# First layer norm's statistics re-divided into five turns through shared tables, with start-up gate spreading and weight splitting re-ordered

A Trainium2 kernel in raw Bass, reviewed for correctness before it was run.

## The reference

~~~python
import numpy as np
import jax
import jax.numpy as jnp
def _softmax(x, axis=-1):
    return jax.nn.softmax(x, axis=axis)
def _gelu(x):
    return jax.nn.gelu(x, approximate=True)
def _silu(x):
    return jax.nn.silu(x)
def _sigmoid(x):
    return jax.nn.sigmoid(x)
def _layernorm(x, axis=-1, eps=1e-05):
    m = jnp.mean(x, axis=axis, keepdims=True)
    v = jnp.var(x, axis=axis, keepdims=True)
    return (x - m) / jnp.sqrt(v + eps)
def _scatter_add(tgt, idx, src, axis=0):
    return tgt.at[idx].add(src)
def _segment_sum(src, seg, n):
    return jax.ops.segment_sum(src, seg, n)
kernel_name = 'mk_flamingo_gated_d1_seqx_r8_f64d92'
def setup_inputs(seed: int=0):
    np.random.seed(seed)
    _w = jnp.asarray
    def _rec_inputs():
        import jax
        import jax.numpy as jnp
        _rk = jax.random.key(seed)
        x = 7.22e-05 + 1 * jax.random.normal(jax.random.fold_in(_rk, 1), (32, 128, 128), jnp.float32)
        _lenS = 128 - jax.random.randint(jax.random.fold_in(_rk, 7), (32,), 0, max(1, 128 // 4) + 1, jnp.int32)
        _lenS2 = 128 - jax.random.randint(jax.random.fold_in(_rk, 8), (32,), 0, max(1, 128 // 4) + 1, jnp.int32)
        itok_S_0_31 = jax.random.randint(jax.random.fold_in(_rk, 11), (128,), 0, 32, jnp.int32)
        _ctx_1024P = jax.random.normal(jax.random.fold_in(_rk, 12), (32, 16, 128), jnp.float32)
        _ctx_1024c = jax.random.dirichlet(jax.random.fold_in(_rk, 512), 0.3 * jnp.ones((16,), jnp.float32), (32, 128))
        _ctx_1024t = jnp.einsum('bsk,bkd->bsd', _ctx_1024c, _ctx_1024P)
        _ctx_1024t = _ctx_1024t * jax.lax.rsqrt(jnp.mean(jnp.square(_ctx_1024t)) + 1e-12) * 0.953939
        ctx_1024 = 0.000121155 + 1.00018 * (_ctx_1024t + 0.3 * jax.random.normal(jax.random.fold_in(_rk, 612), (32, 128, 128), jnp.float32))
        _g = jax.random.normal(jax.random.fold_in(_rk, 9001), (2, 1), jnp.float32)
        _g = jnp.sign(_g) * jnp.maximum(jnp.abs(_g), 1.0) + (_g == 0) * 1.0
        g_xattn = _g[0]
        g_ffn = _g[1]
        return (x, itok_S_0_31, ctx_1024, g_xattn, g_ffn)
    x, itok_S_0_31, ctx_1024, g_xattn, g_ffn = _rec_inputs()
    def _L0_xattn_setup():
        import jax, jax.numpy as jnp
        import numpy as np
        NUM_LAYERS = 32
        IN_SIZE = 128
        OUT_SIZE = 128
        B, S = (32, 32)
        key = jax.random.key(seed)
        k1, k2, k3 = jax.random.split(key, 3)
        x = jax.random.normal(k1, (B, S, IN_SIZE), dtype=jnp.float32)
        layer_idx = jax.random.randint(k2, (S,), 0, NUM_LAYERS, dtype=jnp.int32)
        weight = jax.random.normal(k3, (NUM_LAYERS, OUT_SIZE, IN_SIZE), dtype=jnp.float32)
        return {'x': x, 'layer_idx': layer_idx, 'weight': weight}
    _L0_xattn_all = _L0_xattn_setup()
    _L0_xattn_in = {k: v for k, v in _L0_xattn_all.items() if k in ()}
    del _L0_xattn_all
    def _L0_ffn_setup():
        import jax, jax.numpy as jnp
        import numpy as np
        B, L, D = (2, 256, 128)
        E = 15
        H = D * 1
        K = 3
        T = 1.0
        key = jax.random.key(seed)
        ks = jax.random.split(key, 12)
        s = 0.02
        return {'x': jax.random.normal(ks[0], (B, L, D), dtype=jnp.float32), 'router_W': jax.random.normal(ks[1], (D, E), dtype=jnp.float32) * s, 'router_b': jnp.zeros((E,), dtype=jnp.float32), 'sW1': jax.random.normal(ks[2], (D, H), dtype=jnp.float32) * s, 'sb1': jnp.zeros((H,), dtype=jnp.float32), 'sW2': jax.random.normal(ks[3], (H, D), dtype=jnp.float32) * s, 'sb2': jnp.zeros((D,), dtype=jnp.float32), 'eW1': jax.random.normal(ks[4], (E, D, H), dtype=jnp.float32) * s, 'eb1': jnp.zeros((E, H), dtype=jnp.float32), 'eW2': jax.random.normal(ks[5], (E, H, D), dtype=jnp.float32) * s, 'eb2': jnp.zeros((E, D), dtype=jnp.float32)}
    _L0_ffn_all = _L0_ffn_setup()
    _L0_ffn_in = {k: v for k, v in _L0_ffn_all.items() if k in ('router_W', 'router_b', 'sW1', 'sb1', 'sW2', 'sb2', 'eW1', 'eb1', 'eW2', 'eb2')}
    del _L0_ffn_all
    return {'x': x, 'itok_S_0_31': itok_S_0_31, 'ctx_1024': ctx_1024, 'g_xattn': g_xattn, 'g_ffn': g_ffn, 'L0_ffn_router_W': _L0_ffn_in['router_W'], 'L0_ffn_router_b': _L0_ffn_in['router_b'], 'L0_ffn_sW1': _L0_ffn_in['sW1'], 'L0_ffn_sb1': _L0_ffn_in['sb1'], 'L0_ffn_sW2': _L0_ffn_in['sW2'], 'L0_ffn_sb2': _L0_ffn_in['sb2'], 'L0_ffn_eW1': _L0_ffn_in['eW1'], 'L0_ffn_eb1': _L0_ffn_in['eb1'], 'L0_ffn_eW2': _L0_ffn_in['eW2'], 'L0_ffn_eb2': _L0_ffn_in['eb2']}
def reference(x, itok_S_0_31, ctx_1024, g_xattn, g_ffn, L0_ffn_router_W, L0_ffn_router_b, L0_ffn_sW1, L0_ffn_sb1, L0_ffn_sW2, L0_ffn_sb2, L0_ffn_eW1, L0_ffn_eb1, L0_ffn_eW2, L0_ffn_eb2):
    import jax
    import jax.numpy as jnp
    def _L0_xattn_ref(x, layer_idx, weight):
        import jax, jax.numpy as jnp
        import numpy as np
        NUM_LAYERS = 32
        IN_SIZE = 128
        OUT_SIZE = 128
        B, S = (32, 32)
        w = weight[layer_idx]
        return jnp.einsum('bsd,sod->bso', x, w)
    def _L0_ffn_ref(x, router_W, router_b, sW1, sb1, sW2, sb2, eW1, eb1, eW2, eb2):
        import jax, jax.numpy as jnp
        import numpy as np
        B, L, D = (2, 256, 128)
        E = 15
        H = D * 1
        K = 3
        T = 1.0
        b, l, d = x.shape
        n = b * l
        xt = x.reshape(n, d)
        shared = jax.nn.relu(xt @ sW1 + sb1) @ sW2 + sb2
        logits = xt @ router_W + router_b
        probs = jax.nn.softmax(logits / T, axis=-1)
        top_p, top_i = jax.lax.top_k(probs, K)
        cw = jnp.zeros((n, E), dtype=probs.dtype)
        cw = cw.at[jnp.arange(n)[:, None], top_i].set(top_p)
        h = jax.nn.relu(jnp.einsum('nd,edh->neh', xt, eW1) + eb1)
        ye = jnp.einsum('neh,ehd->ned', h, eW2) + eb2
        routed = jnp.einsum('ned,ne->nd', ye, cw)
        return (shared + routed).reshape(b, l, d)
    x = x + jnp.tanh(g_xattn[0]) * _L0_xattn_ref(_layernorm(x, axis=-1), itok_S_0_31, ctx_1024)
    x = x + jnp.tanh(g_ffn[0]) * _L0_ffn_ref(_layernorm(x, axis=-1), L0_ffn_router_W, L0_ffn_router_b, L0_ffn_sW1, L0_ffn_sb1, L0_ffn_sW2, L0_ffn_sb2, L0_ffn_eW1, L0_ffn_eb1, L0_ffn_eW2, L0_ffn_eb2)
    return x
_drawn_inputs = setup_inputs
def setup_inputs(seed=0):
    import zlib
    import numpy as np
    out = dict(_drawn_inputs(seed))
    spreads = {'L0_ffn_router_b': (0.0, 0.8),
     'L0_ffn_sb1': (0.0, 0.8),
     'L0_ffn_sb2': (0.0, 0.661),
     'L0_ffn_eb1': (0.0, 0.8),
     'L0_ffn_eb2': (0.0, 0.8)}
    factors = {'L0_ffn_router_W': 8.0,
     'L0_ffn_sW1': 8.0,
     'L0_ffn_sW2': 8.0,
     'L0_ffn_eW1': 8.0,
     'L0_ffn_eW2': 8.0}
    for name, (base, spread) in spreads.items():
        noise = np.random.default_rng([zlib.crc32(name.encode()), seed]).standard_normal(out[name].shape)
        drawn = base * np.exp(spread * noise) if base else spread * noise
        out[name] = jnp.asarray(drawn.astype(out[name].dtype))
    for name, factor in factors.items():
        out[name] = (out[name] * factor).astype(out[name].dtype)
    return out
~~~

## The kernel before

This version passed the check below.

Parts that the change does not touch are left out, as marked.

~~~python
import numpy as np
import concourse.bass as bass
from concourse import mybir
from contextlib import ExitStack
F32 = mybir.dt.float32
F32R = mybir.dt.float32r
I32 = mybir.dt.int32
ALU = mybir.AluOpType
ACT = mybir.ActivationFunctionType
AX = mybir.AxisListType
EPS = 1e-5
TOPK = 3
def count(chunk, per, plus=0):
    k, r = chunk
    return k * (2 * per) + (r * per + plus)
def count_slot(chunk, per):
    k, r = chunk
    return k * per + ((r // 2 + 1) * per)
def held(eng, name, value):
    if isinstance(value, int):
        return value
    reg = eng.alloc_register(name)
    eng.reg_mov(reg, value)
    return reg
def before(chunk, n=1):
    return (chunk[0], chunk[1] - n)
def after(chunk):
    return (chunk[0], chunk[1] + 1)
def gated_moe_block(nc, x, itok, ctx_w, g_xattn, g_ffn, router_W, router_b, sW1, sb1, sW2, sb2,
                    eW1, eb1, eW2, eb2, out):
    NB, S, D = x.shape
    NMAT = ctx_w.shape[0]
    E = router_W.shape[1]
    NE = E + 1
    Q = 4
    TI = 4
    CS = Q * TI
    C = CS * NB
    NCHUNK = S // CS
    P = 128
    H = sW1.shape[1]
    assert D == P and H == P and NB == 32 and NCHUNK % 2 == 0
    NZ = 4
    NT = 8
    LAG = 5
    A_USUAL = dict(N1=0, T1=3, XT=3, CR=4, AX=5, S2=7, RS=9, NM=10, N2=10)
    B_USUAL = dict(T2=0, H2=0, LO=1, RT=3, SH=4, EX=4, CH=5, T3=8, CG=8)
    A_FIRST = dict(A_USUAL, CR=5, AX=6)
    del A_FIRST["N1"]
    B_FIRST = dict(T2=2, RT=3, SH=0, EX=0, CH=1, T3=7, CG=7)
    TY, YC, AY = 6, LAG - 1, 7
    def plan(c, last=NCHUNK):
        one, two = after(c), after(after(c))
        return [(one, B_USUAL if c[1] > 0 else B_FIRST)] * (last > 1) + [(two, A_USUAL if c[1] > 0 else A_FIRST)] * (last > 2)
    CTX_LOADS = 4
    CTX_PE, CTX_ACT, CTX_DVE = 6, 4, 2
    HALF = (NCHUNK - 2) * TI // 2
    EARLY = 10
    BW = 32
    CG = 4
    GROUP = [range(0, 2), range(2, 6), range(6, 10), range(10, 15)]
    PADK = TOPK + 5
    EW = E + 5
    DVE_LO = [1, 6, 10, 15]
    POOL_LO = [u for u in range(NE) if u not in DVE_LO]
    def lo_count(chunk, u, mine):
        return count(chunk, len(mine), len([v for v in mine if v <= u]))
    ctx = ExitStack()
    with ctx:
        def sb(name, shape, dt=F32):
            return ctx.enter_context(nc.sbuf_tensor(name, shape, dt))
        def ps(name, shape):
            return ctx.enter_context(nc.psum_tensor(name, shape, F32))
        def sem(name):
            return ctx.enter_context(nc.semaphore(name))
        scratch = nc.dram_tensor("gates_scratch", (NCHUNK, E, C), F32, kind="Internal").ap()
# ... lines 77 to 80 left out
        W2n = sb("W2n", [P, NE, D])
        rWs = sb("rWs", [P, 2, NE], F32R)
        rW = sb("rW", [P, NE])
        rb = sb("rb", [P, E])
        idx_raw, idx_neg, idx = sb("idx_raw", [1, S], I32), sb("idx_neg", [1, S], I32), sb("idx", [1, S], I32)
        gates_in, tg = sb("gates_in", [P, 2]), sb("tg", [P, 2])
        b1rows, b2rows, offS = sb("b1rows", [NE, H]), sb("b2rows", [NE, D]), sb("offS", [2 * BW + NE, D], F32R)
        bT, nb1T, offT = sb("bT", [P, 2, NE]), sb("nb1T", [P, NE]), sb("offT", [P, NE])
        offX = sb("offX", [P, 3, BW])
        NTILE = NCHUNK * TI
        xs = sb("xs", [P, NTILE, D])
        xn = sb("xn", [P, TI, D])
        xn2 = sb("xn2", [P, TI, D])
        xnT = sb("xnT", [P, TI, P])
        Wg = [sb(f"Wg{p}", [P, CS, P]) for p in range(2)]
        x2h = [sb(f"x2h{p}", [P, C], F32R) for p in range(2)]
        x2l = [sb(f"x2l{p}", [P, C], F32R) for p in range(2)]
        stats1, mv1 = sb("stats1", [P, NTILE, 6]), sb("mv1", [P, NTILE, 2])
        veps1, rstd1, nmr1 = sb("veps1", [P, NTILE]), sb("rstd1", [P, NTILE]), sb("nmr1", [P, NTILE])
        stats2, mv2 = sb("stats2", [P, TI, 6]), sb("mv2", [P, TI, 2])
        veps2, rstd2, nmr2 = sb("veps2", [P, TI]), sb("rstd2", [P, TI]), sb("nmr2", [P, TI])
        mhalf = sb("mhalf", [P, NTILE])
        lg = sb("lg", [P, TI, E])
        ex = sb("ex", [P, TI, E])
        mx, sm, rs = sb("mx", [P, TI]), sb("sm", [P, TI]), sb("rs", [P, TI])
        pr = sb("pr", [P, TI, EW])
        rest = sb("rest", [P, TI, EW])
        top = sb("top", [P, TI, 8])
        cw = sb("cw", [P, TI, 4, BW])
        cwT = [sb(f"cwT{p}", [3 * BW + NE, C]) for p in range(2)]
        cwS = [sb(f"cwS{p}", [2 * BW + NE, C], F32R) for p in range(2)]
        cwB = sb("cwB", [P, E, C])
        tall = sb("t", [P, NT, C])
        t = [tall[:, n, :] for n in range(NT)]
        th = [sb(f"th{n}", [P, C], F32R) for n in range(NT)]
# ... lines 116 to 129 left out
        s_ctx = [sem(f"ctx_loaded{n}") for n in range(CTX_LOADS)]
        s_x = [sem("x_first_loaded"), sem("x_second_loaded"), sem("x_rest_loaded")]
        s_wg = [sem(f"gathered{p}") for p in range(2)]
        s_scr = sem("gates_written")
        s_cwb = [sem(f"gates_spread{g}") for g in range(CG)]
        s_out = [sem(f"out_stored{p}") for p in range(2)]
        s_ident, s_idv, s_idxok, s_rwpad, s_tg = (sem(n) for n in
# ... lines 137 to 142 left out
        s_fill, s_mh = sem("fillers_set"), sem("minus_half_set")
        s_bn, s_ag, s_ve, s_rs1, s_nm1, s_xn = (sem(n) for n in
            ("ln1_stats", "ln1_meanvar", "ln1_var_eps", "ln1_rstd", "ln1_shift", "ln1_done"))
        s_bn2, s_ag2, s_ve2, s_rs2, s_nm2, s_xn2 = (sem(n) for n in
# ... lines 147 to 159 left out
        LOOPS = (NCHUNK - 4) // 2
        TAIL = [(LOOPS, 1), (LOOPS, 2), (LOOPS, 3)]
        def load_x(eng, c0, c1, loaded, quarters=range(Q)):
            for q in quarters:
                rows = x.rearrange("b (c q i) d -> q b c (i d)", q=Q, i=TI)[q, :, c0:c1, :]
                eng.dma_start(xs[32 * q:32 * q + 32, c0 * TI:c1 * TI, :].rearrange("p (c i) d -> p c (i d)", i=TI),
                              rows).then_inc(loaded, 16)
        @block.sync
        def _(sp):
# ... lines 169 to 173 left out
            def gather(c, at, own=range(CS)):
                k, r = c
                if r >= 3 and own[0] == 0:
                    sp.wait_ge(s_att, count(before(c, 2), 1, 1))
                if r == 1:
# ... lines 179 to 184 left out
            def write_gates(c):
                k, r = c
                sp.wait_ge(s_cwT, count(c, 1, 1))
                sp.dma_start(scratch[bass.ds(k * 2 + r, 1), :, :].rearrange("a e c -> (a e) c"),
                             cwT[r % 2][3 * BW:3 * BW + E, :]).then_inc(s_scr, 16)
            def spread_gates(c, groups=range(CG)):
                k, r = c
                if groups[0] == 0:
                    written = held(sp, f"written{r}", count(c, 16, 16))
                used = [held(sp, f"used{r}_{g}", count(before(c), NE, GROUP[g][-1] + 2)) if r >= 1 else 0
                        for g in groups]
                if r == 0:
# ... lines 197 to 207 left out
            def store(c):
                k, r = c
                sp.wait_ge(s_fin, count(c, 1, 1))
                for q in range(Q):
                    rows = out[:, bass.ds(k * (2 * CS) + (r * CS + TI * q), TI), :]
                    sp.dma_start(rows.rearrange("b i d -> b (i d)"),
                                 ob[r % 2][32 * q:32 * q + 32, :, :].rearrange("p i d -> p (i d)"))\
                      .then_inc(s_out[r % 2], 16)
            load_x(sp, 0, 1, s_x[0], range(0, 2))
            per = NMAT // CTX_LOADS
            for n in range(CTX_LOADS):
                sp.dma_start(ctxn[:, n * per:(n + 1) * per, :],
                             ctx_w[n * per:(n + 1) * per].rearrange("m o d -> o m d")).then_inc(s_ctx[n], 16)
            sp.dma_start(b1rows[0:E, :], eb1).then_inc(s_bias, 16)
            sp.dma_start(b1rows[E:NE, :], sb1.rearrange("(a n) -> a n", a=1)).then_inc(s_bias, 16)
            sp.dma_start(b2rows[0:E, :], eb2).then_inc(s_bias, 16)
            sp.dma_start(b2rows[E:NE, :], sb2.rearrange("(a n) -> a n", a=1)).then_inc(s_bias, 16)
            sp.dma_start(rW[:, 0:E], router_W).then_inc(s_rw, 16)
            sp.dma_start(rb[:, :], router_b.partition_broadcast(P)).then_inc(s_rw, 16)
            sp.dma_start(W1n[:, 0, :], sW1).then_inc(s_w1, 16)
            sp.dma_start(W1n[:, 1:NE, :], eW1.rearrange("e d h -> d e h")).then_inc(s_w1, 16)
            load_x(sp, 1, 2, s_x[1])
            sp.dma_start(W2n[:, 0, :], sW2).then_inc(s_w2, 16)
            sp.dma_start(W2n[:, 1:NE, :], eW2.rearrange("e h d -> h e d")).then_inc(s_w2, 16)
            load_x(sp, 2, NCHUNK, s_x[2])
            sp.wait_ge(s_idxok, 1)
            gather((0, 1), matrices_of((0, 1)))
            at = matrices_of((0, 2))
            gather((0, 2), at, range(0, EARLY))
            write_gates((0, 0))
            spread_gates((0, 0))
            gather((0, 2), at, range(EARLY, CS))
            def beside(c, left=NCHUNK):
                if left > 3:
                    at = matrices_of(after(after(after(c))))
                    gather(after(after(after(c))), at, range(0, CS // 2))
                if c[1] > 0:
                    store(before(c))
                if left > 1:
                    write_gates(after(c))
                    spread_gates(after(c), range(0, CG - 1))
                if left > 3:
                    gather(after(after(after(c))), at, range(CS // 2, CS))
                if left > 1:
                    spread_gates(after(c), range(CG - 1, CG))
            beside((0, 0))
            with sp.Fori(0, LOOPS) as k:
                for r in (1, 2):
                    beside((k, r))
            for n, c in enumerate(TAIL[:-1]):
                beside(c, len(TAIL) - n)
            store(before(TAIL[-1]))
            store(TAIL[-1])
            for p in range(2):
                sp.wait_ge(s_out[p], 16 * Q * (NCHUNK // 2))
        @block.gpsimd
        def _(pool):
            pool.memset(ident[:, :], 0.0).then_inc(s_ident, 1)
            pool.wait_ge(s_ident, 1)
            pool.affine_select(out=ident[:, :], in_=ident[:, :], compare_op=ALU.not_equal, fill=1.0,
                               base=0, pattern=[[-1, P]], channel_multiplier=1).then_inc(s_ident, 1)
            pool.memset(cw[:, :, :, :], 0.0).then_inc(s_mh, 1)
            pool.memset(offX[:, :, :], 0.0).then_inc(s_zero, 1)
            pool.wait_ge(s_mh, 1)
            pool.memset(cw[:, :, 0:2, E:NE], 1.0)
            pool.memset(cw[:, :, 3, E:NE], 1.0).then_inc(s_fill, 1)
            pool.memset(pr[:, :, E:EW], -1.0).then_inc(s_fill, 1)
            pool.memset(mhalf[:, :], -0.5).then_inc(s_mh, 1)
            pool.memset(xnT0[:, :, :, :], 0.0).then_inc(s_zero, 1)
            pool.wait_ge(s_mh, 2)
            def rsqrt(veps, rstd, ve, rsd, turn):
                pool.wait_ge(ve, turn)
                pool.tensor_tensor(rstd, veps, mhalf[:, 0:veps.shape[-1]], ALU.pow).then_inc(rsd, 1)
            rsqrt(veps1[:, 0:TI], rstd1[:, 0:TI], s_ve, s_rs1, 1)
            rsqrt(veps1[:, TI:2 * TI], rstd1[:, TI:2 * TI], s_ve, s_rs1, 2)
            def lo_w2(m):
                sl = slice(m * NE // 2, (m + 1) * NE // 2)
                pool.wait_ge(s_whi, m + 3)
                pool.tensor_tensor(W2l[:, sl, :], W2n[:, sl, :], W2h[:, sl, :].bitcast(F32),
                                   ALU.subtract).then_inc(s_w2lo, 1)
            rsqrt(veps2[:, :], rstd2[:, :], s_ve2, s_rs2, 1)
            lo_w2(0)
            lo_w2(1)
            rsqrt(veps1[:, 2 * TI:2 * TI + HALF], rstd1[:, 2 * TI:2 * TI + HALF], s_ve, s_rs1, 3)
            rsqrt(veps2[:, :], rstd2[:, :], s_ve2, s_rs2, 2)
            def experts(c, todo):
                for u in range(NE):
                    for f, at in todo:
                        if at.get("RS") == u:
                            rsqrt(veps2[:, :], rstd2[:, :], s_ve2, s_rs2, count(f, 1, 1))
                    if u == 14 and c[1] == 0:
                        rsqrt(veps1[:, 2 * TI + HALF:NTILE], rstd1[:, 2 * TI + HALF:NTILE], s_ve, s_rs1, 4)
                    if u not in POOL_LO:
                        continue
                    n = u % NT
                    pool.wait_ge(s_hi, count(c, NE, u + 1))
                    if c[1] > 0 or u >= NT:
                        pool.wait_ge(s_h2, count(c, NE, u + 1 - NT))
                    pool.tensor_tensor(tl[n][:, :], t[n], th[n][:, :].bitcast(F32),
                                       ALU.subtract).then_inc(s_loP, 1)
            experts((0, 0), plan((0, 0)))
            with pool.Fori(0, LOOPS) as k:
                for r in (1, 2):
                    experts((k, r), plan((k, r)))
            for n, c in enumerate(TAIL):
                experts(c, plan(c, len(TAIL) - n))
        @block.tensor
        def _(pe):
            def product(ps_out, wh, wl, xh, xl, start, stop, inc=None):
                nc.tensor.matmul(ps_out, wh, xh, start=start, stop=False)
                nc.tensor.matmul(ps_out, wh, xl, start=False, stop=False)
# ... lines 319 to 329 left out
            def cross(c):
                pe.wait_ge(s_e1, count(c, 1, 1))
                if c[1] % 2:
                    pe.wait_ge(s_wg[1], count_slot(c, 16 * CS))
                else:
                    pe.wait_ge(s_wg[0], count_slot(before(c, 2), 16 * CS))
                pe.wait_ge(s_x1, count(c, 1))
# ... lines 337 to 363 left out
            def router(c):
# ... lines 365 to 371 left out
                for i in range(TI):
                    sl = slice(i * P, (i + 1) * P)
                    nc.tensor.matmul(misc[:, i * 2 * NE:(i + 1) * 2 * NE], x2h[p][:, sl],
                                     rWs[:, :, :].rearrange("p h e -> p (h e)"), start=True, stop=False)
                    mm = nc.tensor.matmul(misc[:, i * 2 * NE:i * 2 * NE + NE], x2l[p][:, sl], rWs[:, 0, :],
                                          start=False, stop=True)
                mm.then_inc(s_lg, 1)
            def transpose_gates(c, more=True):
                pe.wait_ge(s_cw, count(c, 1, 1))
                bank = att if c[1] > 0 else tp
                if more and c[1] > 0:
                    pe.wait_ge(s_x1, count(c, 1, 2))
                for i in range(TI):
                    mm = nc.tensor.transpose(bank[0:3 * BW + NE, i * P:(i + 1) * P],
                                             cw[:, i, :, :].rearrange("p b e -> p (b e)")[:, 0:3 * BW + NE], ident[:, :])
                mm.then_inc(s_t3, 1)
            def first(c, u):
                p = c[1] % 2
                if u == 0:
                    pe.wait_ge(s_x2l, count(c, 1, 1))
                if c[1] == 0 and u == NZ - 1:
                    pe.wait_ge(s_offr, 1)
                if c[1] > 0 or u >= NZ:
# ... lines 395 to 397 left out
            def second(c, u):
                n = u % NT
                if u == 0 and c[1] > 0:
                    pe.wait_ge(s_ys, count(c, 1))
                pe.wait_ge(s_hi, count(c, NE, u + 1))
                if u in POOL_LO:
                    pe.wait_ge(s_loP, lo_count(c, u, POOL_LO))
                else:
                    pe.wait_ge(s_loD, lo_count(c, u, DVE_LO))
                product(y[:, :], W2h[:, u, :], W2l[:, u, :], th[n][:, :], tl[n][:, :],
# ... lines 408 to 418 left out
            def transpose_ctx(m):
                pe.wait_ge(s_ctx[m * CTX_LOADS * TI // NMAT], 16)
                if m >= NZ:
                    pe.wait_ge(s_ctD if m % 2 else s_ctA, (m - NZ) // 2 + 1)
                for i in range(TI):
                    mm = nc.tensor.transpose(z[m % NZ][:, i * P:(i + 1) * P], ctxn[:, m * TI + i, :], ident[:, :])
# ... lines 425 to 456 left out
            pe.wait_ge(s_wlo, 2)
            def experts(c, todo, left=NCHUNK):
                for u in range(NE):
                    first(c, u)
                    if u == LAG - 1 and c[1] == 0:
                        pe.wait_ge(s_w2lo, 2)
                    if u >= LAG:
                        second(c, u - LAG)
                    elif c[1] > 0:
                        second(before(c), NE + u - LAG)
                    if u == LAG - 1 and c[1] > 0:
                        finish_y(before(c))
                    for f, at in todo:
# ... lines 470 to 477 left out
                        if at.get("T3") == u:
                            transpose_gates(f, left > 2)
                    if u == TY and c[1] > 0:
                        transpose_y(before(c), after(c) if left > 1 else c)
            experts((0, 0), plan((0, 0)))
            with pe.Fori(0, LOOPS) as k:
                for r in (1, 2):
                    experts((k, r), plan((k, r)))
            for n, c in enumerate(TAIL):
                experts(c, plan(c, len(TAIL) - n), len(TAIL) - n)
            for u in range(NE - LAG, NE):
                second(c, u)
# ... lines 490 to 492 left out
        def _(act):
            act.dma_start(idx_raw[:, :], itok.rearrange("(a n) -> a n", a=1)).then_inc(s_idx, 16)
            load_x(act, 0, 1, s_x[0], range(2, Q))
            act.dma_start(gates_in[:, 0:1], g_xattn.partition_broadcast(P)).then_inc(s_gate, 16)
            act.dma_start(gates_in[:, 1:2], g_ffn.partition_broadcast(P)).then_inc(s_gate, 16)
            def norm(c, i0, dst, rstd, nmr, done, dyn):
                k, r = c
                for i in (i0, i0 + 1):
                    at = bass.ds(k * (2 * TI) + (r * TI + i), 1)
                    own = at if dyn else slice(i, i + 1)
                    last = nc.scalar.activation(dst[:, i, :], xs[:, at, :].rearrange("p a d -> p (a d)"),
                                                ACT.Identity, bias=nmr[:, own], scale=rstd[:, own])
                last.then_inc(done, 1)
            def norm1(c, i0):
                norm(c, i0, xn, rstd1, nmr1, s_xn, True)
            def norm2(c, i0):
                norm(c, i0, xn2, rstd2, nmr2, s_xn2, False)
# ... lines 510 to 523 left out
            def copy_gates(c):
                act.wait_ge(s_t3, count(c, 1, 1))
                if c[1] > 1:
                    act.wait_ge(s_y, count(before(c), 1))
                    act.wait_ge(s_scr, count(before(c), 16))
                bank = att if c[1] > 0 else tp
                nc.scalar.activation(cwT[c[1] % 2][3 * BW:3 * BW + NE, :], bank[3 * BW:3 * BW + NE, :], ACT.Copy)\
                  .then_inc(s_cwT, 1)
# ... lines 532 to 537 left out
            def experts(c, todo):
                for u in range(NE):
# ... lines 540 to 550 left out
                    for f, at in todo:
# ... lines 552 to 560 left out
                        if at.get("EX") == u:
                            exps(f)
                        if at.get("CG") == u:
                            copy_gates(f)
                    if u == YC and c[1] > 0:
                        copy_y(before(c))
            def copy_ctx(m):
# ... lines 568 to 570 left out
            def hi_weights(raw, hi, loaded, m):
                sl = slice(m * NE // 2, (m + 1) * NE // 2)
                act.wait_ge(loaded, 32)
                nc.scalar.activation(hi[:, sl, :].rearrange("p e h -> p (e h)"),
                                     raw[:, sl, :].rearrange("p e h -> p (e h)"), ACT.Copy).then_inc(s_whi, 1)
            for m in range(0, CTX_ACT, 2):
                copy_ctx(m)
            act.wait_ge(s_nm1, 1)
            norm1((0, 0), 0)
            norm1((0, 0), 2)
# ... lines 581 to 584 left out
            for q in range(Q):
                own = slice(32 * q, 32 * q + 32)
                last = nc.scalar.activation(xnT0[:, :, q, own], tp[:, :].rearrange("p (i t) -> p i t", i=TI)[:, :, own],
                                            ACT.Copy)
            last.then_inc(s_e1, 1)
            act.wait_ge(s_gate, 32)
            nc.scalar.activation(tg[:, :], gates_in[:, :], ACT.Tanh).then_inc(s_tg, 1)
            hi_weights(W1n, W1h, s_w1, 0)
            hi_weights(W1n, W1h, s_w1, 1)
            act.wait_ge(s_nm1, 2)
            act.wait_ge(s_t1, 1)
            norm1((0, 1), 0)
# ... lines 597 to 599 left out
            act.wait_ge(s_nm2, 1)
            norm2((0, 0), 0)
            norm2((0, 0), 2)
            hi_x2((0, 0))
            hi_weights(W2n, W2h, s_w2, 1)
            exps((0, 0))
            copy_gates((0, 0))
            act.wait_ge(s_nm1, 3)
            act.wait_ge(s_t1, 2)
            norm1((0, 2), 0)
            norm1((0, 2), 2)
            act.wait_ge(s_nm2, 2)
            act.wait_ge(s_t2, 1)
            norm2((0, 1), 0)
            norm2((0, 1), 2)
            hi_x2((0, 1))
            experts((0, 0), plan((0, 0)))
            act.wait_ge(s_nm1, 4)
            with act.Fori(0, LOOPS) as k:
                for r in (1, 2):
                    experts((k, r), plan((k, r)))
            for n, c in enumerate(TAIL):
                experts(c, plan(c, len(TAIL) - n))
            copy_y(c)
        @block.vector
        def _(dve):
            def means(stats, mv, veps, first, n, bn, ag, ve, turn, filled=False):
                if filled:
                    dve.wait_ge(s_fill, 2)
                dve.wait_ge(bn, turn)
                for i in range(first, first + n):
                    last = nc.vector.bn_aggr(mv[:, i, :], stats[:, i, :])
                last.then_inc(ag, 1)
                dve.wait_ge(ag, turn)
                nc.vector.tensor_scalar_add(veps[:, first:first + n], mv[:, first:first + n, 1], EPS).then_inc(ve, 1)
            def shifts(mv, rstd, nmr, first, n, rsd, nm, turn):
                dve.wait_ge(rsd, turn)
                nc.vector.scalar_tensor_tensor(nmr[:, first:first + n], mv[:, first:first + n, 0], -1.0,
                                               rstd[:, first:first + n], ALU.mult, ALU.mult).then_inc(nm, 1)
            def stats1_of(first, n, turn):
                dve.wait_ge(s_x[min(first // TI, 2)], 16 * Q)
                for i in range(first, first + n):
                    bn = nc.vector.bn_stats(stats1[:, i, :], xs[:, i, :])
                if turn:
                    bn.then_inc(s_bn, 1)
            def x_of(c, i=0, n=TI):
                k, r = c
                return xs[:, bass.ds(k * (2 * TI) + (r * TI + i), n), :].rearrange("p i d -> p (i d)")
            def add_cross(c):
                dve.wait_ge(s_att, count(c, 1, 1))
                if c[1] > 0:
                    dve.wait_ge(s_xn, count(c, 2, 2))
                nc.vector.scalar_tensor_tensor(x_of(c), att[:, :], tg[:, 0:1], x_of(c), ALU.mult, ALU.add)\
                  .then_inc(s_x1, 1)
            def stats2_of(c, i0):
                for i in (i0, i0 + 1):
                    last = nc.vector.bn_stats(stats2[:, i, :], x_of(c, i, 1))
                last.then_inc(s_bn2, 1)
            def lo_x2(c):
                p = c[1] % 2
                dve.wait_ge(s_x2h, count(c, 1, 1))
                nc.vector.tensor_tensor(x2l[p][:, :], tp[:, :], x2h[p][:, :].bitcast(F32),
# ... lines 662 to 677 left out
            def choose(c):
# ... lines 679 to 686 left out
                for i in range(TI):
                    last = nc.vector.max(top[:, i, :], pr[:, i, 0:E])
                last.then_inc(s_top, 1)
                dve.wait_ge(s_top, count(c, 1, 1))
                nc.vector.memset(top[:, :, TOPK:8], -1.0).then_inc(s_low, 1)
                dve.wait_ge(s_fill, 2)
                dve.wait_ge(s_low, count(c, 1, 1))
                for i in range(TI):
                    last = nc.vector.match_replace(rest[:, i, :], top[:, i, :], pr[:, i, :], 0.0)
                last.then_inc(s_mr, 1)
                dve.wait_ge(s_mr, count(c, 1, 1))
                if c[1] > 0:
# ... lines 699 to 702 left out
                for b in range(2):
                    last = nc.vector.tensor_copy(hi[:, :, b, :], cw[:, :, 3, 0:E])
                last.then_inc(s_cwh, 1)
                dve.wait_ge(s_cwh, count(c, 1, 1))
                nc.vector.tensor_tensor(cw[:, :, 2, 0:E].bitcast(F32R), cw[:, :, 3, 0:E], cw[:, :, 0, 0:E], ALU.subtract)\
# ... lines 708 to 716 left out
            def scale(c, u):
# ... lines 718 to 720 left out
                if r > 0 or u >= NT:
                    v = (u - NT) % NE
                    of = c if u >= NT else before(c)
                    dve.wait_ge(s_hi, count(c, NE, u + 1 - NT))
                    if v in POOL_LO:
                        dve.wait_ge(s_loP, lo_count(of, v, POOL_LO))
                    else:
                        dve.wait_ge(s_loD, lo_count(of, v, DVE_LO))
                if u == 0:
                    nc.vector.tensor_scalar(t[n], z[u % NZ][:, :], nb1T[:, 0:1], None, ALU.max).then_inc(s_a, 1)
                    return
                for g, es in enumerate(GROUP):
# ... lines 733 to 736 left out
            def low(c, u):
# ... lines 738 to 741 left out
                nc.vector.tensor_tensor(tl[n][:, :], t[n], th[n][:, :].bitcast(F32),
                                        ALU.subtract).then_inc(s_loD, 1)
            def aggregate2(c, turn):
                dve.wait_ge(s_fill, 2)
                dve.wait_ge(s_bn2, turn)
                for i in range(TI):
                    last = nc.vector.bn_aggr(mv2[:, i, :], stats2[:, i, :])
                last.then_inc(s_ag2, 1)
                dve.wait_ge(s_ag2, count(c, 1, 1))
                nc.vector.tensor_scalar_add(veps2[:, :], mv2[:, :, 1], EPS).then_inc(s_ve2, 1)
            def experts(c, todo):
                turn = 0
                for u in range(NE):
                    for f, at in todo:
                        if at.get("S2") == u:
                            turn = held(dve, f"ln2_turn{f[1]}", count(f, 2, 2))
                            if at["AX"] < u:
                                dve.wait_ge(s_x1, count(f, 1, 1))
                    scale(c, u)
                    if u - 1 in DVE_LO:
                        low(c, u - 1)
                    if c[1] == 0:
                        if 10 <= u < 10 + HALF // TI:
                            stats1_of(2 * TI + HALF + TI * (u - 10), TI, 4 if u == 9 + HALF // TI else 0)
                        if u == 13:
                            means(stats1, mv1, veps1, 2 * TI + HALF, HALF, s_bn, s_ag, s_ve, 4)
                        if u == NE - 1:
                            shifts(mv1, rstd1, nmr1, 2 * TI + HALF, HALF, s_rs1, s_nm1, 4)
                    for f, at in todo:
                        if at.get("AX") == u:
                            add_cross(f)
                            if at["S2"] == u:
                                dve.wait_ge(s_x1, count(f, 1, 1))
                        if at.get("S2") == u:
                            stats2_of(f, 0)
                        if at.get("S2") == u - 1:
                            stats2_of(f, 2)
                            aggregate2(f, turn)
                        if at.get("NM") == u:
                            shifts(mv2, rstd2, nmr2, 0, TI, s_rs2, s_nm2, count(f, 1, 1))
                        if at.get("LO") == u:
                            lo_x2(f)
                        if at.get("SH") == u:
                            shift_logits(f)
                        if at.get("CH") == u:
                            choose(f)
                    if u == AY and c[1] > 0:
                        add_y(before(c))
                if NE - 1 in DVE_LO:
                    low(c, NE - 1)
            dve.wait_ge(s_idx, 16)
            nc.vector.tensor_scalar(idx_neg[:, :], idx_raw[:, :], 0.0, float(NMAT), ALU.is_lt, ALU.mult).then_inc(s_idv, 1)
            dve.wait_ge(s_idv, 1)
            nc.vector.tensor_tensor(idx_raw[:, :], idx_raw[:, :], idx_neg[:, :], ALU.add).then_inc(s_idv, 1)
            dve.wait_ge(s_idv, 2)
            nc.vector.tensor_scalar(idx[:, :], idx_raw[:, :], 0.0, float(NMAT - 1), ALU.max, ALU.min).then_inc(s_idxok, 1)
            def copy_ctx(m):
                dve.wait_ge(s_ctp, m + 1)
                nc.vector.tensor_copy(ctxT[:, m * TI:(m + 1) * TI, :].rearrange("p m o -> p (m o)"), z[m % NZ][:, :])\
                  .then_inc(s_ctD, 1)
            stats1_of(0, TI, 1)
            means(stats1, mv1, veps1, 0, TI, s_bn, s_ag, s_ve, 1)
            for m in range(1, CTX_DVE, 2):
                copy_ctx(m)
            shifts(mv1, rstd1, nmr1, 0, TI, s_rs1, s_nm1, 1)
            for m in range(CTX_DVE + 1, NMAT // TI, 2):
                copy_ctx(m)
            nc.vector.memset(rW[:, E:NE], 0.0).then_inc(s_rwpad, 1)
            dve.wait_ge(s_rwpad, 1)
            dve.wait_ge(s_rw, 32)
            nc.vector.tensor_copy(rWs[:, 0, :], rW[:, :]).then_inc(s_wrest, 1)
            dve.wait_ge(s_wrest, 1)
            nc.vector.tensor_tensor(rWs[:, 1, :], rW[:, :], rWs[:, 0, :].bitcast(F32), ALU.subtract).then_inc(s_wrest, 1)
            dve.wait_ge(s_b1T, 1)
            nc.vector.tensor_copy(bT[:, :, :].rearrange("p b e -> p (b e)"), misc[:, 0:2 * NE]).then_inc(s_b1c, 1)
            nc.vector.tensor_scalar(nb1T[:, 0:1], misc[:, E:NE], -1.0, None, ALU.mult)
            nc.vector.tensor_scalar(nb1T[:, 1:NE], misc[:, 0:E], -1.0, None, ALU.mult).then_inc(s_b1c, 1)
            stats1_of(TI, TI, 2)
            means(stats1, mv1, veps1, TI, TI, s_bn, s_ag, s_ve, 2)
            def lo_w1(m):
                dve.wait_ge(s_whi, m + 1)
                sl = slice(m * NE // 2, (m + 1) * NE // 2)
                nc.vector.tensor_tensor(W1l[:, sl, :], W1n[:, sl, :], W1h[:, sl, :].bitcast(F32),
                                        ALU.subtract).then_inc(s_wlo, 1)
            lo_w1(0)
            shifts(mv1, rstd1, nmr1, TI, TI, s_rs1, s_nm1, 2)
            dve.wait_ge(s_tg, 1)
            dve.wait_ge(s_xn, 2)
            add_cross((0, 0))
            dve.wait_ge(s_x1, 1)
            stats2_of((0, 0), 0)
            stats2_of((0, 0), 2)
            aggregate2((0, 0), 2)
            shifts(mv2, rstd2, nmr2, 0, TI, s_rs2, s_nm2, 1)
            dve.wait_ge(s_off, 1)
            nc.vector.tensor_tensor(offT[:, :], z[NZ - 1][:, 0:NE], bT[:, 1, :], ALU.add).then_inc(s_off2, 1)
            dve.wait_ge(s_off2, 1)
            dve.wait_ge(s_zero, 1)
            nc.vector.tensor_copy(offX[:, 0, 0:NE].bitcast(F32R), offT[:, :])
            nc.vector.tensor_copy(offX[:, 2, 0:NE].bitcast(F32R), offT[:, :]).then_inc(s_offh, 1)
            dve.wait_ge(s_offh, 1)
            nc.vector.tensor_tensor(offX[:, 1, 0:NE].bitcast(F32R), offT[:, :], offX[:, 0, 0:NE], ALU.subtract)\
              .then_inc(s_offc, 1)
            lo_w1(1)
            stats1_of(2 * TI, HALF - TI, 0)
            lo_x2((0, 0))
            stats1_of(TI + HALF, TI, 3)
            means(stats1, mv1, veps1, 2 * TI, HALF, s_bn, s_ag, s_ve, 3)
            dve.wait_ge(s_fill, 2)
            shift_logits((0, 0))
            dve.wait_ge(s_offT, 1)
            nc.vector.tensor_copy(offS[:, :], z[NZ - 1][0:2 * BW + NE, 0:P]).then_inc(s_offr, 1)
            choose((0, 0))
            add_cross((0, 1))
            dve.wait_ge(s_x1, 2)
            stats2_of((0, 1), 0)
            stats2_of((0, 1), 2)
            aggregate2((0, 1), 4)
            shifts(mv1, rstd1, nmr1, 2 * TI, HALF, s_rs1, s_nm1, 3)
            shifts(mv2, rstd2, nmr2, 0, TI, s_rs2, s_nm2, 2)
            lo_x2((0, 1))
            experts((0, 0), plan((0, 0)))
            with dve.Fori(0, LOOPS) as k:
                for r in (1, 2):
                    experts((k, r), plan((k, r)))
            for n, c in enumerate(TAIL):
                experts(c, plan(c, len(TAIL) - n))
            add_y(c)
_INS = ['x', 'itok_S_0_31', 'ctx_1024', 'g_xattn', 'g_ffn', 'L0_ffn_router_W', 'L0_ffn_router_b', 'L0_ffn_sW1',
        'L0_ffn_sb1', 'L0_ffn_sW2', 'L0_ffn_sb2', 'L0_ffn_eW1', 'L0_ffn_eb1', 'L0_ffn_eW2', 'L0_ffn_eb2']
def kernel(**inputs):
    import numpy as _np
    import concourse.bacc as _bacc
    from concourse import mybir as _mybir
    from concourse.bass_utils import run_bass_kernel_spmd as _run
    nc = _bacc.Bacc("TRN2", target_bir_lowering=False, num_devices=1)
    arrays, args = {}, []
    for name in _INS:
        a = _np.ascontiguousarray(inputs[name])
        arrays[f"in_{name}"] = a
        args.append(nc.dram_tensor(f"in_{name}", a.shape, _mybir.dt.from_np(a.dtype), kind="ExternalInput").ap())
    x = arrays["in_x"]
    out = nc.dram_tensor("out_dram", x.shape, _mybir.dt.from_np(x.dtype), kind="ExternalOutput").ap()
# ... lines 885 to 888 left out
~~~

## The change

The first layer norm's statistics, mean/variance, inverse root and shift are now driven by one table, `LN1`, which gives the chunks of each of five turns. Of chunks 2–7, only chunk 2 is normalised before the expert loop starts. Chunks 3–4 and 5–7 are spread over the first chunk's expert steps as `LATE` lists, so less vector work stands in front of the first experts. The start-up order also changes: `lo_w1(1)` moves earlier, and the last two gate groups of chunk 0 are spread after the remaining gather.

~~~diff
--- before.py
+++ after.py
@@ -53,9 +53,11 @@
         one, two = after(c), after(after(c))
         return [(one, B_USUAL if c[1] > 0 else B_FIRST)] * (last > 1) + [(two, A_USUAL if c[1] > 0 else A_FIRST)] * (last > 2)
     CTX_LOADS = 4
     CTX_PE, CTX_ACT, CTX_DVE = 6, 4, 2
-    HALF = (NCHUNK - 2) * TI // 2
+    LN1 = [(0, 1), (1, 1), (2, 1), (3, 2), (5, NCHUNK - 5)]
+    LATE = {3: dict(stats=[8, 9], mean=10, rsqrt=11, shift=12),
+            4: dict(stats=[11, 12, 13], mean=14, rsqrt=15, shift=15)}
     EARLY = 10
     BW = 32
     CG = 4
     GROUP = [range(0, 2), range(2, 6), range(6, 10), range(10, 15)]
@@ -94,9 +96,9 @@
         xnT = sb("xnT", [P, TI, P])
         Wg = [sb(f"Wg{p}", [P, CS, P]) for p in range(2)]
         x2h = [sb(f"x2h{p}", [P, C], F32R) for p in range(2)]
         x2l = [sb(f"x2l{p}", [P, C], F32R) for p in range(2)]
-        stats1, mv1 = sb("stats1", [P, NTILE, 6]), sb("mv1", [P, NTILE, 2])
+        stat1, mv1 = sb("stat1", [P, NTILE, 6]), sb("mv1", [P, NTILE, 2])
         veps1, rstd1, nmr1 = sb("veps1", [P, NTILE]), sb("rstd1", [P, NTILE]), sb("nmr1", [P, NTILE])
         stats2, mv2 = sb("stats2", [P, TI, 6]), sb("mv2", [P, TI, 2])
         veps2, rstd2, nmr2 = sb("veps2", [P, TI]), sb("rstd2", [P, TI]), sb("nmr2", [P, TI])
         mhalf = sb("mhalf", [P, NTILE])
@@ -234,10 +236,11 @@
             gather((0, 1), matrices_of((0, 1)))
             at = matrices_of((0, 2))
             gather((0, 2), at, range(0, EARLY))
             write_gates((0, 0))
-            spread_gates((0, 0))
+            spread_gates((0, 0), range(0, 2))
             gather((0, 2), at, range(EARLY, CS))
+            spread_gates((0, 0), range(2, CG))
             def beside(c, left=NCHUNK):
                 if left > 3:
                     at = matrices_of(after(after(after(c))))
                     gather(after(after(after(c))), at, range(0, CS // 2))
@@ -277,27 +280,32 @@
             pool.wait_ge(s_mh, 2)
             def rsqrt(veps, rstd, ve, rsd, turn):
                 pool.wait_ge(ve, turn)
                 pool.tensor_tensor(rstd, veps, mhalf[:, 0:veps.shape[-1]], ALU.pow).then_inc(rsd, 1)
-            rsqrt(veps1[:, 0:TI], rstd1[:, 0:TI], s_ve, s_rs1, 1)
-            rsqrt(veps1[:, TI:2 * TI], rstd1[:, TI:2 * TI], s_ve, s_rs1, 2)
+            def rsqrt1(turn):
+                first, n = LN1[turn]
+                sl = slice(first * TI, (first + n) * TI)
+                rsqrt(veps1[:, sl], rstd1[:, sl], s_ve, s_rs1, turn + 1)
+            rsqrt1(0)
+            rsqrt1(1)
             def lo_w2(m):
                 sl = slice(m * NE // 2, (m + 1) * NE // 2)
                 pool.wait_ge(s_whi, m + 3)
                 pool.tensor_tensor(W2l[:, sl, :], W2n[:, sl, :], W2h[:, sl, :].bitcast(F32),
                                    ALU.subtract).then_inc(s_w2lo, 1)
             rsqrt(veps2[:, :], rstd2[:, :], s_ve2, s_rs2, 1)
             lo_w2(0)
             lo_w2(1)
-            rsqrt(veps1[:, 2 * TI:2 * TI + HALF], rstd1[:, 2 * TI:2 * TI + HALF], s_ve, s_rs1, 3)
+            rsqrt1(2)
             rsqrt(veps2[:, :], rstd2[:, :], s_ve2, s_rs2, 2)
             def experts(c, todo):
                 for u in range(NE):
                     for f, at in todo:
                         if at.get("RS") == u:
                             rsqrt(veps2[:, :], rstd2[:, :], s_ve2, s_rs2, count(f, 1, 1))
-                    if u == 14 and c[1] == 0:
-                        rsqrt(veps1[:, 2 * TI + HALF:NTILE], rstd1[:, 2 * TI + HALF:NTILE], s_ve, s_rs1, 4)
+                    for turn, at in LATE.items():
+                        if c[1] == 0 and at["rsqrt"] == u:
+                            rsqrt1(turn)
                     if u not in POOL_LO:
                         continue
                     n = u % NT
                     pool.wait_ge(s_hi, count(c, NE, u + 1))
@@ -613,9 +621,9 @@
             norm2((0, 1), 0)
             norm2((0, 1), 2)
             hi_x2((0, 1))
             experts((0, 0), plan((0, 0)))
-            act.wait_ge(s_nm1, 4)
+            act.wait_ge(s_nm1, len(LN1))
             with act.Fori(0, LOOPS) as k:
                 for r in (1, 2):
                     experts((k, r), plan((k, r)))
             for n, c in enumerate(TAIL):
@@ -635,14 +643,22 @@
             def shifts(mv, rstd, nmr, first, n, rsd, nm, turn):
                 dve.wait_ge(rsd, turn)
                 nc.vector.scalar_tensor_tensor(nmr[:, first:first + n], mv[:, first:first + n, 0], -1.0,
                                                rstd[:, first:first + n], ALU.mult, ALU.mult).then_inc(nm, 1)
-            def stats1_of(first, n, turn):
-                dve.wait_ge(s_x[min(first // TI, 2)], 16 * Q)
-                for i in range(first, first + n):
-                    bn = nc.vector.bn_stats(stats1[:, i, :], xs[:, i, :])
-                if turn:
-                    bn.then_inc(s_bn, 1)
+            def stats1(turn, chunk=None):
+                first, n = LN1[turn]
+                for ch in range(first, first + n) if chunk is None else [chunk]:
+                    dve.wait_ge(s_x[min(ch, 2)], 16 * Q)
+                    for i in range(ch * TI, ch * TI + TI):
+                        last = nc.vector.bn_stats(stat1[:, i, :], xs[:, i, :])
+                if ch == first + n - 1:
+                    last.then_inc(s_bn, 1)
+            def means1(turn):
+                first, n = LN1[turn]
+                means(stat1, mv1, veps1, first * TI, n * TI, s_bn, s_ag, s_ve, turn + 1)
+            def shifts1(turn):
+                first, n = LN1[turn]
+                shifts(mv1, rstd1, nmr1, first * TI, n * TI, s_rs1, s_nm1, turn + 1)
             def x_of(c, i=0, n=TI):
                 k, r = c
                 return xs[:, bass.ds(k * (2 * TI) + (r * TI + i), n), :].rearrange("p i d -> p (i d)")
             def add_cross(c):
@@ -759,15 +775,17 @@
                                 dve.wait_ge(s_x1, count(f, 1, 1))
                     scale(c, u)
                     if u - 1 in DVE_LO:
                         low(c, u - 1)
-                    if c[1] == 0:
-                        if 10 <= u < 10 + HALF // TI:
-                            stats1_of(2 * TI + HALF + TI * (u - 10), TI, 4 if u == 9 + HALF // TI else 0)
-                        if u == 13:
-                            means(stats1, mv1, veps1, 2 * TI + HALF, HALF, s_bn, s_ag, s_ve, 4)
-                        if u == NE - 1:
-                            shifts(mv1, rstd1, nmr1, 2 * TI + HALF, HALF, s_rs1, s_nm1, 4)
+                    for turn, at in LATE.items():
+                        if c[1] > 0:
+                            continue
+                        if u in at["stats"]:
+                            stats1(turn, LN1[turn][0] + at["stats"].index(u))
+                        if u == at["mean"]:
+                            means1(turn)
+                        if u == at["shift"]:
+                            shifts1(turn)
                     for f, at in todo:
                         if at.get("AX") == u:
                             add_cross(f)
                             if at["S2"] == u:
@@ -798,13 +816,13 @@
             def copy_ctx(m):
                 dve.wait_ge(s_ctp, m + 1)
                 nc.vector.tensor_copy(ctxT[:, m * TI:(m + 1) * TI, :].rearrange("p m o -> p (m o)"), z[m % NZ][:, :])\
                   .then_inc(s_ctD, 1)
-            stats1_of(0, TI, 1)
-            means(stats1, mv1, veps1, 0, TI, s_bn, s_ag, s_ve, 1)
+            stats1(0)
+            means1(0)
             for m in range(1, CTX_DVE, 2):
                 copy_ctx(m)
-            shifts(mv1, rstd1, nmr1, 0, TI, s_rs1, s_nm1, 1)
+            shifts1(0)
             for m in range(CTX_DVE + 1, NMAT // TI, 2):
                 copy_ctx(m)
             nc.vector.memset(rW[:, E:NE], 0.0).then_inc(s_rwpad, 1)
             dve.wait_ge(s_rwpad, 1)
@@ -815,25 +833,26 @@
             dve.wait_ge(s_b1T, 1)
             nc.vector.tensor_copy(bT[:, :, :].rearrange("p b e -> p (b e)"), misc[:, 0:2 * NE]).then_inc(s_b1c, 1)
             nc.vector.tensor_scalar(nb1T[:, 0:1], misc[:, E:NE], -1.0, None, ALU.mult)
             nc.vector.tensor_scalar(nb1T[:, 1:NE], misc[:, 0:E], -1.0, None, ALU.mult).then_inc(s_b1c, 1)
-            stats1_of(TI, TI, 2)
-            means(stats1, mv1, veps1, TI, TI, s_bn, s_ag, s_ve, 2)
+            stats1(1)
+            means1(1)
             def lo_w1(m):
                 dve.wait_ge(s_whi, m + 1)
                 sl = slice(m * NE // 2, (m + 1) * NE // 2)
                 nc.vector.tensor_tensor(W1l[:, sl, :], W1n[:, sl, :], W1h[:, sl, :].bitcast(F32),
                                         ALU.subtract).then_inc(s_wlo, 1)
             lo_w1(0)
-            shifts(mv1, rstd1, nmr1, TI, TI, s_rs1, s_nm1, 2)
+            shifts1(1)
             dve.wait_ge(s_tg, 1)
             dve.wait_ge(s_xn, 2)
             add_cross((0, 0))
             dve.wait_ge(s_x1, 1)
             stats2_of((0, 0), 0)
             stats2_of((0, 0), 2)
             aggregate2((0, 0), 2)
             shifts(mv2, rstd2, nmr2, 0, TI, s_rs2, s_nm2, 1)
+            lo_w1(1)
             dve.wait_ge(s_off, 1)
             nc.vector.tensor_tensor(offT[:, :], z[NZ - 1][:, 0:NE], bT[:, 1, :], ALU.add).then_inc(s_off2, 1)
             dve.wait_ge(s_off2, 1)
             dve.wait_ge(s_zero, 1)
@@ -841,13 +860,11 @@
             nc.vector.tensor_copy(offX[:, 2, 0:NE].bitcast(F32R), offT[:, :]).then_inc(s_offh, 1)
             dve.wait_ge(s_offh, 1)
             nc.vector.tensor_tensor(offX[:, 1, 0:NE].bitcast(F32R), offT[:, :], offX[:, 0, 0:NE], ALU.subtract)\
               .then_inc(s_offc, 1)
-            lo_w1(1)
-            stats1_of(2 * TI, HALF - TI, 0)
+            stats1(2)
             lo_x2((0, 0))
-            stats1_of(TI + HALF, TI, 3)
-            means(stats1, mv1, veps1, 2 * TI, HALF, s_bn, s_ag, s_ve, 3)
+            means1(2)
             dve.wait_ge(s_fill, 2)
             shift_logits((0, 0))
             dve.wait_ge(s_offT, 1)
             nc.vector.tensor_copy(offS[:, :], z[NZ - 1][0:2 * BW + NE, 0:P]).then_inc(s_offr, 1)
@@ -856,9 +873,9 @@
             dve.wait_ge(s_x1, 2)
             stats2_of((0, 1), 0)
             stats2_of((0, 1), 2)
             aggregate2((0, 1), 4)
-            shifts(mv1, rstd1, nmr1, 2 * TI, HALF, s_rs1, s_nm1, 3)
+            shifts1(2)
             shifts(mv2, rstd2, nmr2, 0, TI, s_rs2, s_nm2, 2)
             lo_x2((0, 1))
             experts((0, 0), plan((0, 0)))
             with dve.Fori(0, LOOPS) as k:
~~~

## The check

The check is the build for the chip, then a run in the instruction-level simulator with its race detector on. The run must end, and the outputs must be finite and agree with the reference within bounds. The ways it can end:

A. it passes
B. a data race: two accesses to the same memory (SBUF, PSUM or DRAM) that nothing orders, a PSUM bank conflict among them
C. a semaphore race: a wait that different increments can meet, or an increment or clear that is not ordered with a wait and can change what the wait sees
D. deadlock or hang: instructions wait on each other for ever, whether the build finds the cycle, the simulator stops, or the run times out
E. NaN or inf turns up in an output or on the way
F. wrong values: finite, but they differ from the reference by more than the check allows
G. a read of memory that was never written or still holds another tile's data, or an access out of bounds
H. the build refuses the kernel: no space, an operand or instruction that the hardware rules do not allow, or a check of the builder such as low-precision accumulation
I. the chip stops the program with an error

## The review, before the run

Sizes: `NCHUNK` = 8, `TI` = 4, `NE` = 16, `NTILE` = 32, `LOOPS` = 2. `LN1` covers chunks 0, 1, 2, 3–4 and 5–7, which is all eight, each once.

**Turn counts, safe.** `stats1` increments `s_bn` only at a turn's last chunk. `means1`, `rsqrt1` and `shifts1` all use `turn + 1`, so `s_bn`, `s_ag`, `s_ve`, `s_rs1` and `s_nm1` each run 1 to 5. ACT's `act.wait_ge(s_nm1, 3)` before `norm1((0, 2), 0)` is met by turn 2, which is chunk 2. Chunk 3 is first normalised in trip (0, 1), after `act.wait_ge(s_nm1, len(LN1))`.

**Late turns and deadlock, safe.**
- DVE takes turn 3's statistics at u = 8 and 9, its mean at 10 and its shift at 12. Pool's `rsqrt1(3)` comes at u = 11, behind `low` work up to u = 9, which needs only earlier DVE steps.
- Turn 4's mean is at 14. Pool reaches `rsqrt1(4)` after its u = 14 subtraction, which needs `scale(14)`. DVE issues that before its u = 15 wait. No cycle appears.

**Buffers, safe.** `stat1`, `mv1`, `veps1`, `rstd1` and `nmr1` slices are disjoint between turns. The `xs` loads are guarded by `s_x[min(ch, 2)]`. `mhalf` is wide enough for 12 columns.

**Start-up moves.** `lo_w1(1)` needs `s_whi` ≥ 2, which ACT produces without any later DVE result. `spread_gates` was already called with a split group range, though not for r = 0. Part of its body is not shown, so a small risk remains there.

**Least trusted place: DVE `experts`.** The function already has a local `turn`. At the top of step S2 it is set for the second layer norm:

`turn = held(dve, f"ln2_turn{f[1]}", count(f, 2, 2))`

It is consumed one step later by `aggregate2(f, turn)`, where it becomes `dve.wait_ge(s_bn2, turn)`. The new loop between the two is `for turn, at in LATE.items():`. It rebinds that same local. Its `if c[1] > 0: continue` skips the body but not the rebinding, so `turn` is 4 after every pass, in every chunk.

Worked for chunk (0, 2) inside `experts((0, 0), …)`, where S2 = 7:
- At u = 7, `turn` = count((0, 2), 2, 2) = 6. The LATE loop then makes it 4, and `stats2_of(f, 0)` raises `s_bn2` to 5.
- At u = 8, `turn` is again 4. `stats2_of(f, 2)` issues two `bn_stats` into `stats2`, the second raising `s_bn2` to 6. `aggregate2(f, 4)` follows directly.
- `s_bn2` ≥ 4 was already met by chunk 1, since `aggregate2((0, 1), 4)` waited for it. `s_fill` ≥ 2 is also long met.

So `bn_aggr(mv2[:, i, :], stats2[:, i, :])` reads `stats2` while nothing orders it after the `bn_stats` just issued. Tiles 2 and 3 have no other wait in between. Later chunks need 8, 10 and so on, and also wait for 4.

Both instructions are on the Vector engine, but program order is not enough. The Trainium skill's VectorE page says the DRAIN does not make a same-engine read-after-write safe without a semaphore. This kernel follows that rule everywhere, for example `dve.wait_ge(ag, turn)` and `dve.wait_ge(s_x1, 2)`. The race detector should report the write and read of `stats2`. In-order simulated values may well be correct, and a wait that is too low cannot hang.

The `at` rebinding is harmless because the following `for f, at in todo` sets it again. Pool's loop of the same form has no outer `turn` to lose.

Chances: A 4%, B 87%, C 3%, D 1%, E 1%, F 2%, G 1%, H 1%, I 0%.

Forecast: B.

## The result

The version failed with a data race.

~~~text
RaceCondition: Single-core race (core 0)
READ(stats2) without proper synchronization with prior op WRITE(stats2) which is DVE instruction #126, but this READ is only synchronized with DVE instructions through #123.
Prior Instruction I-3855 : DVE BNStats out=[dt.float32@stats2_set:[[24, 128], [1, 6]]] in=[dt.float32@xs_set+1024:[[4096, 128], [1, 128]]] 
Current Instruction I-3870 : DVE BNStatsAggregate wait:S[ln2_stats]>=4 out=[dt.float32@mv2_set:[[8, 128], [1, 2]]] in=[dt.float32@stats2_set:[[24, 128], [1, 6]]] 
~~~

## The repair

A later version passed the same check. Against the failing version:

~~~diff
--- before.py
+++ after.py
@@ -770,27 +770,25 @@
                 for u in range(NE):
                     for f, at in todo:
                         if at.get("S2") == u:
                             turn = held(dve, f"ln2_turn{f[1]}", count(f, 2, 2))
                             if at["AX"] < u:
                                 dve.wait_ge(s_x1, count(f, 1, 1))
                     scale(c, u)
                     if u - 1 in DVE_LO:
                         low(c, u - 1)
-                    for turn, at in LATE.items():
-                        if c[1] > 0:
-                            continue
+                    for late, at in LATE.items() if c[1] == 0 else ():
                         if u in at["stats"]:
-                            stats1(turn, LN1[turn][0] + at["stats"].index(u))
+                            stats1(late, LN1[late][0] + at["stats"].index(u))
                         if u == at["mean"]:
-                            means1(turn)
+                            means1(late)
                         if u == at["shift"]:
-                            shifts1(turn)
+                            shifts1(late)
                     for f, at in todo:
                         if at.get("AX") == u:
                             add_cross(f)
                             if at["S2"] == u:
                                 dve.wait_ge(s_x1, count(f, 1, 1))
                         if at.get("S2") == u:
                             stats2_of(f, 0)
                         if at.get("S2") == u - 1:
                             stats2_of(f, 2)
~~~

## Why

**The fault.** In the DVE `experts`, one name serves two purposes. At the top of step S2 it takes the second layer norm's target:

`turn = held(dve, f"ln2_turn{f[1]}", count(f, 2, 2))`

One step later `aggregate2(f, turn)` uses it in `dve.wait_ge(s_bn2, turn)`. Between the two, the change added `for turn, at in LATE.items():`. `LATE` has keys 3 and 4, so `turn` is 4 whenever that loop has ended. The guard `if c[1] > 0: continue` skips the work but not the binding.

**The arithmetic.** The failing trip is `experts((0, 0), …)` preparing chunk (0, 2).

- `A_FIRST` puts AX at 6 and S2 at 7. The right target is count((0, 2), 2, 2) = 6.
- Each chunk makes two `stats2_of` calls, so chunks 0 and 1 have already taken `s_bn2` to 4.
- `stats2_of(f, 0)` at u = 7 is the fifth increment, and `stats2_of(f, 2)` at u = 8 is the sixth.
- `aggregate2` waits for 4, which chunk 1 met long before. It therefore orders `bn_aggr` behind none of chunk 2's four `bn_stats`.

**The message.**

- The reader's `wait:S[ln2_stats]>=4` is this overwritten target.
- The write reads `xs_set+1024`. Counted in elements, as the row step of 4096 is, that is tile 8, the first tile of chunk 2. It goes to `stats2` tile 0, and the reading `BNStatsAggregate` is also on tile 0.
- The numbers fit as well. The wait on `s_x1` at the start of u = 7 covers chunk 2's `add_cross`. Then come `scale(c, 7)`, `low(c, 6)` and the first `bn_stats`. If `scale` and `low` issue one instruction each, those are #123, #124, #125 and #126. Parts of both are left out above, so this numbering is a fit and not a proof.

**The repair.** The cure is the new name, `for late, at in …`, together with the uses of `late` in `stats1`, `means1` and `shifts1`. `turn` then keeps the value 6. Only the last `bn_stats` of chunk 2 can bring `s_bn2` to that value, so the wait again covers all four writes. This restores the missing order and does not merely silence the check.

Replacing the `continue` with `LATE.items() if c[1] == 0 else ()` also stops the loop from binding anything when c[1] > 0. On its own, with the old name kept, it would not have cured the reported trip, because there c[1] is 0 (not run). The rename with the old `continue` should be enough (not run).

The other edits stay as they were in the passing version and have nothing to do with this fault: the five turns of `LN1`, the split `spread_gates`, the earlier `lo_w1(1)`, and Pool's `LATE` loop, which has no outer `turn` to lose.

**Not settled.** The run stopped at the first race, so nothing shows whether the values would have been wrong. The same low wait in the `Fori` trips and the tail follows from the code, but no run reached a report there.

## On a chip

The code leaves the order unguaranteed, and the Trainium skill's page on VectorE perf modes says that program order and the DRAIN do not make a same-engine read-after-write safe. Harm is not shown, though: the same page measured, on other pairs of instructions, that one intervening DVE op removes the staleness, and here at least three DVE instructions stand between each `bn_stats` and the `bn_aggr` of the same tile.

## The review in hindsight

The review named the fault, its line and its class. The deciding step was to follow the local `turn` from its assignment through the new loop to its use. The remark that `continue` "skips the body but not the rebinding" extends this to the later trips; in the reported trip c[1] is 0 and the `continue` is not taken. The numbers then showed the wait to be already met: 4 against a needed 6.

Two points were too narrow.

- It wrote "Tiles 2 and 3 have no other wait in between", which suggests that tiles 0 and 1 might be covered. The tool reported tile 0. The waits printed in `scale` at u = 8 are for `s_hi` and a low-part count of an early expert, and the `stats1` wait is for a load. None of these shows chunk 2's first `bn_stats` complete.
- It took the skill page's rule as the ground for the race but left out that page's remark that one intervening DVE op removes the staleness. That remark bears on the chip, not on the forecast.

## What to carry to other kernels

When a change adds a loop inside a function that generates instructions, list the loop variables and check each against locals set earlier and used later: a Python `for` rebinds its name even on passes that `continue`. Then put numbers into every wait whose target passes through such a local. A wait whose target is too low does not itself block, and here the build did not refuse it; it surfaced as a race between two instructions of one engine.
